# A change to a kernel

A Trainium2 kernel in Tile for eight cores. Each change is traced through the code before it is run; then its result is given, and at the end why.

## The inputs

From the reference program:

~~~python
kernel_name = 'mk_decoder_preln_d1_seqx_r2_706232'
~~~

The reference program's inputs, by name, type and shape, before any split over the cores:

~~~text
x: bfloat16 [1, 4096, 512]
ctx_1024: bfloat16 [1, 3202, 512]
L0_attn_qk_w: bfloat16 [512, 1024]
L0_attn_qk_b: bfloat16 [1024]
L0_attn_lepe_w: bfloat16 [3, 512, 512]
L0_attn_lepe_b: bfloat16 [512]
L0_xattn_Wk: bfloat16 [512, 512]
L0_xattn_Wv: bfloat16 [512, 512]
L0_xattn_bv: bfloat16 [512]
L0_xattn_Wq: bfloat16 [512, 512]
L0_xattn_bq: bfloat16 [512]
L0_xattn_Wo: bfloat16 [512, 512]
L0_xattn_bo: bfloat16 [512]
L0_ffn_w1: bfloat16 [2048, 512]
L0_ffn_b1: bfloat16 [2048]
L0_ffn_w2: bfloat16 [512, 2048]
L0_ffn_b2: bfloat16 [512]
~~~

## The kernel

This version passes the check below.

~~~python
import numpy as np
import concourse.bass as bass
import concourse.tile as tile
from concourse import mybir
BF = mybir.dt.bfloat16
I32 = mybir.dt.int32
F32 = mybir.dt.float32
AF = mybir.ActivationFunctionType
OP = mybir.AluOpType
AX = mybir.AxisListType
W8 = ("core_a", "core_b", "hbm")
N, D, H, KC = 4096, 512, 2048, 3202
R = N // 8
KT = 25
def input_shard_spec():
    return {
        "L0_ffn_w1": (W8, None),
        "L0_ffn_w2": (W8, None),
        "L0_xattn_Wk": (None, W8),
        "L0_xattn_Wo": (W8, None),
    }
def _bf(a):
    import ml_dtypes
    return np.ascontiguousarray(a).astype(ml_dtypes.bfloat16)
def _tables():
    j = np.arange(256, dtype=np.float64)
    theta = (1.0 / np.float32(10000.0) ** (j.astype(np.float32) / np.float32(256))).astype(np.float32)
    ang = (np.arange(N, dtype=np.float32)[:, None] * theta[None, :]).astype(np.float64)
    cs = np.stack([np.cos(ang), np.sin(ang)], 0)
    rk = cs.reshape(2, 8, 4, 128, 256).transpose(1, 3, 0, 2, 4)
    rq = cs.reshape(2, 8, 512, 2, 128).transpose(1, 4, 0, 3, 2)
    return _bf(rk.reshape(8, 128, 2048)), _bf(rq.reshape(8, 128, 2048))
def kernel(tc, ins, outs):
    nc = tc.nc
    out = outs[0][:]
    ins = {k: v[:] for k, v in ins.items()}
    x = ins["x"][0]
    ctx = ins["ctx_1024"][0]
    qk_w, qk_b = ins["L0_attn_qk_w"], ins["L0_attn_qk_b"]
    lepe_w, lepe_b = ins["L0_attn_lepe_w"], ins["L0_attn_lepe_b"]
    Wk, Wv, bv = ins["L0_xattn_Wk"], ins["L0_xattn_Wv"], ins["L0_xattn_bv"]
    Wq, bq = ins["L0_xattn_Wq"], ins["L0_xattn_bq"]
    Wo, bo = ins["L0_xattn_Wo"], ins["L0_xattn_bo"]
    w1, b1, w2, b2 = (ins["L0_ffn_" + k] for k in ("w1", "b1", "w2", "b2"))
    rk_np, rq_np = _tables()
    rk_d = nc.inline_tensor(rk_np, name="rope_rows")
    rq_d = nc.inline_tensor(rq_np, name="rope_cols")
    id_d = nc.inline_tensor(_bf(np.eye(128)), name="ident_bf")
    hm = np.ones((8, 2, 1), np.float32)
    hm[0, 0] = 0.0
    hm[7, 1] = 0.0
    hm_d = nc.inline_tensor(hm, name="halo_mask")
    hs = np.zeros((128, 4, 8), np.float32)
    for p in range(128):
        for tl in range(4):
            hs[p, tl, (tl % 2) * 4 + p // 32] = 1.0 / N
    hs_d = nc.inline_tensor(hs.reshape(128, 32), name="head_sel")
    GR = [list(range(8))]
    import contextlib
    with contextlib.ExitStack() as es:
        sb = es.enter_context(tc.sbuf_pool(name="sb", bufs=1))
        wk = es.enter_context(tc.sbuf_pool(name="wk", bufs=2))
        ps = es.enter_context(tc.psum_pool(name="ps", bufs=1))
        def T(shape, dt, name, **kw):
            return sb.tile(shape, dt, name=name, tag=kw.pop("tag", name), **kw)
        def P(shape, dt, tag, bufs):
            return ps.tile(shape, dt, name=tag, tag=tag, bufs=bufs)
        pid = nc.sync.partition_id()
        xt = T([128, 4, D], BF, "xt")
        halo = T([2, D], BF, "halo")
        ident = T([128, 128], BF, "ident")
        nc.scalar.preload_act_table_set("natural_log_exp_and_others")
        kbr = T([1, D], BF, "kbr")
        nc.scalar.dma_start(out=kbr[:], in_=qk_b[512:1024].unsqueeze(0))
        nc.scalar.dma_start(out=ident[:], in_=id_d[:, :])
        for h in range(2):
            nc.sync.dma_start(out=xt[:, 2 * h:2 * h + 2, :],
                              in_=x[bass.ds(pid * R + h * 256, 256), :].rearrange("(t p) d -> p t d", p=128))
        qkw = T([128, 4, 1024], BF, "qkw")
        nc.sync.dma_start(out=qkw[:, :, 512:1024], in_=qk_w[:, 512:1024].rearrange("(c p) n -> p c n", p=128))
        rk = T([128, 2, 4, 256], BF, "rk")
        rq = T([128, 2, 2, 512], BF, "rq")
        nc.sync.dma_start(out=halo[0:1, :], in_=x[bass.ds((pid * R + (N - 1)) % N, 1), :])
        nc.sync.dma_start(out=halo[1:2, :], in_=x[bass.ds((pid * R + R) % N, 1), :])
        nc.sync.dma_start(out=rk[:].rearrange("p a t j -> p (a t j)"), in_=rk_d[bass.ds(pid, 1), :, :].rearrange("o p f -> (o p) f"))
        nc.sync.dma_start(out=qkw[:, :, 0:512], in_=qk_w[:, 0:512].rearrange("(c p) n -> p c n", p=128))
        hmask = T([2, 1], F32, "hmask")
        nc.sync.dma_start(out=hmask[:], in_=hm_d[bass.ds(pid, 1), :, :].rearrange("o p f -> (o p) f"))
        vec = T([28, 128], BF, "vec")
        nc.gpsimd.dma_start(out=vec[0:16, :], in_=b1.rearrange("(t p) -> t p", p=128))
        nc.gpsimd.dma_start(out=vec[16:20, :], in_=bq.rearrange("(t p) -> t p", p=128))
        nc.gpsimd.dma_start(out=vec[20:24, :], in_=bv.rearrange("(t p) -> t p", p=128))
        for e in range(2):
            nc.gpsimd.dma_start(
                out=vec[24 + 2 * e:26 + 2 * e, :],
                in_=qk_b[0:512].rearrange("(t p e) -> e t p", p=128, e=2)[e])
        lw = T([128, 3, 4, D], BF, "lw")
        for i in range(3):
            nc.sync.dma_start(out=lw[:, i], in_=lepe_w[i].rearrange("(c p) n -> p c n", p=128))
        csh = T([100, 4, D], BF, "csh")
        nc.sync.dma_start(out=csh[:], in_=ctx[bass.ds(pid * 400, 400), :].rearrange("(j p) d -> p j d", p=100))
        nc.sync.dma_start(out=rq[:].rearrange("p a t n -> p (a t n)"), in_=rq_d[bass.ds(pid, 1), :, :].rearrange("o p f -> (o p) f"))
        Wq_s = T([128, 4, D], BF, "Wq_s")
        Wv_s = T([128, 4, D], BF, "Wv_s")
        nc.sync.dma_start(out=Wq_s[:], in_=Wq.rearrange("(c p) n -> p c n", p=128))
        Wk_s = T([128, 4, 64], BF, "Wk_s")
        nc.sync.dma_start(out=Wk_s[:], in_=Wk.rearrange("(c p) n -> p c n", p=128))
        Wo_s = T([64, D], BF, "Wo_s")
        nc.sync.dma_start(out=Wo_s[:], in_=Wo[:, :])
        nc.sync.dma_start(out=Wv_s[:], in_=Wv.rearrange("(c p) n -> p c n", p=128))
        hsel = T([128, 4, 8], F32, "hsel")
        nc.sync.dma_start(out=hsel[:].rearrange("p a b -> p (a b)"), in_=hs_d[:, :])
        lbB = T([128, D], BF, "lbB")
        nc.sync.dma_start(out=lbB[:], in_=lepe_b.unsqueeze(0).to_broadcast([128, D]))
        w1_s = T([128, 2, D], BF, "w1_s")
        nc.sync.dma_start(out=w1_s[:], in_=w1.rearrange("(j p) d -> p j d", p=128))
        w2_s = T([64, H], BF, "w2_s")
        nc.sync.dma_start(out=w2_s[:], in_=w2[:, :])
        ctNt = T([2, D], BF, "ctNt")
        nc.sync.dma_start(out=ctNt[:], in_=ctx[3200:3202, :])
        eps = T([128, 1], F32, "eps")
        nc.vector.memset(eps[:], 1e-5)
        mhalf = T([128, 1], F32, "mhalf")
        nc.vector.memset(mhalf[:], -0.5)
        mone = T([128, 1], F32, "mone")
        nc.vector.memset(mone[:], -1.0)
        ones_f = T([128, 1], F32, "ones_f")
        nc.vector.memset(ones_f[:], 1.0)
        ones_b = T([128, 128], BF, "ones_b")
        nc.vector.memset(ones_b[:], 1.0)
        shA = T([128, 258], BF, "shA")
        shL = T([128, 2], F32, "shL")
        shM = T([128, 4, 64], BF, "shM")
        gM = T([128, 4, 512], BF, "gM")
        gA = T([128, 8, 258], BF, "gA")
        gL = T([128, 8, 2], F32, "gL")
        shKV = T([128, 260], BF, "shKV")
        gKV = T([128, 8, 260], BF, "gKV")
        shB = T([128, 4, 400], BF, "shB")
        gB = T([128, 4, 3200], BF, "gB")
        shC = T([128, 4, 256], BF, "shC")
        gC = T([128, 8, 4, 256], BF, "gC")
        shD = T([128, 16, 64], BF, "shD")
        def gather(cc, dst, src, sem, pat):
            inc = cc.remote_dma_broadcast_einops(dst[:], src[:], remote_sem=sem, repeat=pat)
            cc.wait_inc(sem, inc, acquire=[dst[:]])
        def ln_stats(src, np_, nm, pool=False):
            st = wk.tile([np_, 6], F32, name=nm + "st", tag="st", bufs=4)
            nc.vector.bn_stats(out=st[:], in_=src)
            mv = wk.tile([np_, 2], F32, name=nm + "mv", tag="mv", bufs=4)
            nc.vector.bn_aggr(out=mv[:], in_=st[:])
            rs = wk.tile([np_, 1], F32, name=nm + "rs", tag="rs", bufs=4)
            lg = wk.tile([np_, 1], F32, name=nm + "lg", tag="lg", bufs=4)
            if pool:
                nc.gpsimd.tensor_add(out=lg[:], in0=mv[:, 1:2], in1=eps[0:np_, :])
                nc.gpsimd.tensor_tensor(out=rs[:], in0=lg[:], in1=mhalf[0:np_, :], op=OP.pow)
            else:
                nc.scalar.activation(out=lg[:], in_=mv[:, 1:2], func=AF.Ln, bias=eps[0:np_, :])
                nc.scalar.activation(out=rs[:], in_=lg[:], func=AF.Exp, scale=-0.5)
            return mv, rs
        def layer_norm(src, dst, np_, nm, pool=False):
            mv, rs = ln_stats(src, np_, nm, pool)
            nc.vector.tensor_scalar(out=dst, in0=src, scalar1=mv[:, 0:1], scalar2=rs[:, 0:1],
                                    op0=OP.subtract, op1=OP.mult)
        xn = T([128, 4, D], BF, "xn")
        xnT = T([128, 4, 514], BF, "xnT")
        kk = T([128, 4, 2, 256], BF, "kk")
        for t in range(4):
            layer_norm(xt[:, t, :], xn[:, t, :], 128, f"ln1_{t}")
            tp = P([128, 4, 128], BF, "t", 2)
            for c in range(4):
                nc.tensor.transpose(tp[:, c, :], xn[:, t, c * 128:(c + 1) * 128], ident[:])
            nc.scalar.copy(out=xnT[:, :, 1 + t * 128:1 + t * 128 + 128], in_=tp[:])
        for t in range(4):
            pk = P([128, D], F32, "acc", 4)
            nc.tensor.matmul(pk[:], lhsT=ones_b[0:1, :], rhs=kbr[:], start=True, stop=False)
            for c in range(4):
                nc.tensor.matmul(pk[:], lhsT=xnT[:, c, 1 + t * 128:129 + t * 128], rhs=qkw[:, c, 512:1024],
                                 start=False, stop=(c == 3))
            pke = pk[:].rearrange("p (j e) -> p e j", e=2)
            ke = wk.tile([128, 2, 256], BF, name="ke", tag="ke")
            nc.scalar.activation(out=ke[:], in_=pke, func=AF.Exp)
            nc.vector.tensor_scalar(out=ke[:], in0=ke[:], scalar1=1.0, scalar2=None, op0=OP.min)
            nc.vector.scalar_tensor_tensor(out=kk[:, t, :, :], in0=pke, scalar=1.0, in1=ke[:], op0=OP.add, op1=OP.max)
        krp = T([128, 4, 512], BF, "krp")
        for h in range(2):
            ts = slice(2 * h, 2 * h + 2)
            ke_, ko_ = kk[:, ts, 0, :], kk[:, ts, 1, :]
            cs_, sn_ = rk[:, 0, ts, :], rk[:, 1, ts, :]
            a1 = wk.tile([128, 2, 256], BF, name="a1", tag="a1", bufs=1)
            a2 = wk.tile([128, 2, 256], BF, name="a2", tag="a2", bufs=1)
            nc.gpsimd.tensor_mul(out=a2[:], in0=ko_, in1=sn_)
            nc.vector.tensor_mul(out=a1[:], in0=ke_, in1=cs_)
            nc.vector.tensor_sub(out=krp[:, ts, 0:256], in0=a1[:], in1=a2[:])
            a3 = wk.tile([128, 2, 256], BF, name="a3", tag="a3", bufs=1)
            a4 = wk.tile([128, 2, 256], BF, name="a4", tag="a4", bufs=1)
            nc.vector.tensor_mul(out=a3[:], in0=ko_, in1=cs_)
            nc.vector.tensor_mul(out=a4[:], in0=ke_, in1=sn_)
            nc.vector.tensor_add(out=krp[:, ts, 256:512], in0=a3[:], in1=a4[:])
        pkv = P([128, 4, 128], F32, "s", 2)
        for hp in range(4):
            for t in range(4):
                nc.tensor.matmul(pkv[:, hp, :], lhsT=krp[:, t, hp * 128:hp * 128 + 128],
                                 rhs=xn[:, t, hp * 128:hp * 128 + 128], start=(t == 0), stop=(t == 3))
        pkm = P([128, 4], F32, "t", 2)
        for tl in range(4):
            for t in range(4):
                nc.tensor.matmul(pkm[:, tl:tl + 1], lhsT=kk[:, t, tl // 2, (tl % 2) * 128:(tl % 2) * 128 + 128],
                                 rhs=ones_b[:, 0:1], start=(t == 0), stop=(t == 3))
        kvv = shKV[:, 0:256].rearrange("p (a b) -> p a b", a=4)
        nc.vector.tensor_copy(out=kvv[0:64], in_=pkv[0:64, :, 0:64])
        nc.scalar.copy(out=kvv[64:128], in_=pkv[64:128, :, 64:128])
        nc.vector.tensor_copy(out=shKV[:, 256:260], in_=pkm[:])
        hn = T([2, D], BF, "hn")
        mvh, rsh = ln_stats(halo[:], 2, "halo")
        rsm = T([2, 1], F32, "rsm")
        nc.vector.tensor_mul(out=rsm[:], in0=rsh[:], in1=hmask[:])
        nc.vector.tensor_scalar(out=hn[:], in0=halo[:], scalar1=mvh[:, 0:1], scalar2=rsm[:, 0:1],
                                op0=OP.subtract, op1=OP.mult)
        tp = P([128, 4, 2], BF, "t", 2)
        for c in range(4):
            nc.tensor.transpose(tp[:, c, :], hn[:, c * 128:(c + 1) * 128], ident[0:2, 0:2])
        nc.vector.tensor_copy(out=xnT[:, :, 0:1], in_=tp[:, :, 0:1])
        nc.vector.tensor_copy(out=xnT[:, :, 513:514], in_=tp[:, :, 1:2])
        vecT = T([128, 28], F32, "vecT")
        vecTb = T([128, 28], BF, "vecTb")
        tp = P([128, 28], BF, "t", 2)
        nc.tensor.transpose(tp[:], vec[:], ident[0:28, 0:28])
        nc.vector.tensor_copy(out=vecT[:], in_=tp[:])
        nc.vector.tensor_copy(out=vecTb[:], in_=tp[:])
        qb1 = T([128, 4], F32, "qb1")
        nc.vector.tensor_scalar(out=qb1[:], in0=vecT[:, 24:28], scalar1=1.0, scalar2=None, op0=OP.add)
        qT = T([128, 2, 2, R], BF, "qT")
        for e in range(2):
            for tl in range(2):
                pq = P([128, R], F32, "acc", 4)
                for c in range(4):
                    w = qkw[:, c, tl * 256:tl * 256 + 256].rearrange("p (j e) -> p e j", e=2)[:, e, :]
                    nc.tensor.matmul(pq[:], lhsT=w, rhs=xnT[:, c, 1:513], start=(c == 0), stop=(c == 3))
                bi = 2 * e + tl
                qe = wk.tile([128, R], BF, name="qe", tag="ke")
                nc.scalar.activation(out=qe[:], in_=pq[:], func=AF.Exp, bias=vecT[:, 24 + bi:25 + bi])
                nc.vector.tensor_scalar(out=qe[:], in0=qe[:], scalar1=1.0, scalar2=None, op0=OP.min)
                nc.vector.scalar_tensor_tensor(out=qT[:, e, tl, :], in0=pq[:], scalar=qb1[:, bi:bi + 1], in1=qe[:],
                                               op0=OP.add, op1=OP.max)
        qrT = T([128, 4, R], BF, "qrT", tag="csh")
        qa = T([128, 4, R], BF, "qa", tag="krp")
        qb = T([128, 4, R], BF, "qb", tag="kk")
        nc.gpsimd.tensor_mul(out=qa[:, 2:4], in0=qT[:, 1], in1=rq[:, 1])
        nc.vector.tensor_mul(out=qa[:, 0:2], in0=qT[:, 0], in1=rq[:, 0])
        nc.gpsimd.tensor_mul(out=qb[:, 2:4], in0=qT[:, 0], in1=rq[:, 1])
        nc.vector.tensor_mul(out=qb[:, 0:2], in0=qT[:, 1], in1=rq[:, 0])
        nc.vector.tensor_sub(out=qrT[:, 0:2, :], in0=qa[:, 0:2], in1=qa[:, 2:4])
        nc.vector.tensor_add(out=qrT[:, 2:4, :], in0=qb[:, 0:2], in1=qb[:, 2:4])
        kvB = T([128, 4, 128], BF, "kvB")
        nc.gpsimd.memset(kvB[:], 0.0)
        es.enter_context(tc.manual_schedule(engines={mybir.EngineType.PE}))
        pcs = {}
        xl = T([128, 4, D], F32, "xl")
        def conv(t, i0, i1):
            if i0 == 0:
                pcs[t] = P([128, D], F32, "acc", 4)
                nc.gpsimd.tensor_add(out=xl[:, t, :], in0=xt[:, t, :], in1=lbB[:])
            pc = pcs[t]
            for i in range(i0, i1):
                tap, c = divmod(i, 4)
                nc.tensor.matmul(pc[:], lhsT=xnT[:, c, t * 128 + tap:t * 128 + tap + 128], rhs=lw[:, tap, c, :],
                                 start=(i == 0), stop=(i == 11))
            if i1 == 12:
                nc.vector.tensor_tensor(out=xl[:, t, :], in0=pc[:], in1=xl[:, t, :], op=OP.add)
        def csh_tp(c):
            tp = P([128, 4, 100], BF, "t", 2)
            for j in range(4):
                nc.tensor.transpose(tp[:, j, :], csh[:, j, c * 128:c * 128 + 128], ident[0:100, 0:100])
            nc.scalar.copy(out=shB[:, c, :], in_=tp[:].rearrange("p j n -> p (j n)"))
        pM = P([128, 4, 64], F32, "s", 2)
        for c in range(4):
            for e in range(4):
                nc.tensor.matmul(pM[:, c, :], lhsT=Wq_s[:, e, c * 128:c * 128 + 128], rhs=Wk_s[:, e, :],
                                 start=(e == 0), stop=(e == 3))
        nc.scalar.copy(out=shM[:], in_=pM[:])
        csh_tp(0)
        csh_tp(1)
        conv(0, 0, 4)
        csh_tp(2)
        conv(0, 4, 8)
        csh_tp(3)
        conv(0, 8, 12)
        tp = P([128, 4, 64], BF, "t", 2)
        for c in range(4):
            nc.tensor.transpose(tp[:, c, :], Wo_s[:, c * 128:c * 128 + 128], ident[0:64, 0:64])
        WoT = T([128, 4, 64], BF, "WoT")
        nc.scalar.copy(out=WoT[:], in_=tp[:])
        def uprep():
            pU = P([128, 4 * 64 + 2], F32, "s", 2)
            for c in range(4):
                for f in range(4):
                    nc.tensor.matmul(pU[:, c * 64:c * 64 + 64], lhsT=Wv_s[:, f, c * 128:c * 128 + 128], rhs=WoT[:, f, :],
                                     start=(f == 0), stop=(f == 3))
            for i, w in enumerate((Wk_s, WoT)):
                for o in (0, 64):
                    for e in range(4):
                        v = 16 + 4 * i + e
                        nc.tensor.matmul(pU[o:o + 64, 256 + i:257 + i], lhsT=w[:, e, :], rhs=vecTb[:, v:v + 1],
                                         start=(e == 0), stop=(e == 3))
            nc.scalar.copy(out=shA[:], in_=pU[:])
        with tc.collective(replica_groups=GR, shared_outs=[t[:] for t in (gM, gA, gKV, gB)], sems=4) as cc:
            sM, sA, sKV, sB = cc.sems
            gather(cc, gKV, shKV, sKV, "R p f -> S p R f")
            gather(cc, gM, shM, sM, "R p c f -> S p c (R f)")
            gather(cc, gB, shB, sB, "R p c f -> S p c (R f)")
            conv(1, 0, 4)
            uprep()
            gather(cc, gA, shA, sA, "R p f -> S p R f")
            b_trig = cc.last_trigger
        ctN = T([128, KT, D], BF, "ctN")
        boB = T([128, D], BF, "boB", tag="halo")
        b2B = T([128, D], BF, "b2B", tag="hn")
        def late_load(**kw):
            d = nc.sync.dma_start(**kw)
            tc.add_manual_dep(d.ins, b_trig.ins.name,
                              mybir.DependencyInfo(mybir.DependencyClass.Sync, mybir.DependencyReason.DATA),
                              reason="after the sends")
        for q in range(5):
            late_load(out=ctN[:, 5 * q:5 * q + 5, :],
                      in_=ctx[640 * q:640 * q + 640, :].rearrange("(k p) d -> p k d", p=128))
        late_load(out=boB[:], in_=bo.unsqueeze(0).to_broadcast([128, D]))
        late_load(out=b2B[:], in_=b2.unsqueeze(0).to_broadcast([128, D]))
        pkvs = P([128, 260], F32, "s", 2)
        for r in range(8):
            nc.tensor.matmul(pkvs[:], lhsT=ident[:], rhs=gKV[:, r, :], start=(r == 0), stop=(r == 7))
        kvs = pkvs[:, 0:256].rearrange("p (a b) -> p a b", a=4)
        kms = T([128, 4], F32, "kms")
        nc.vector.tensor_copy(out=kms[:], in_=pkvs[:, 256:260])
        nc.scalar.mul(out=kvB[0:64, :, 0:64], in_=kvs[0:64], mul=1.0 / 64)
        nc.scalar.mul(out=kvB[64:128, :, 64:128], in_=kvs[64:128], mul=1.0 / 64)
        conv(1, 4, 8)
        kmB = T([128, 4, 8], BF, "kmB")
        nc.vector.tensor_tensor(out=kmB[:], in0=hsel[:], in1=kms[:].unsqueeze(2).to_broadcast([128, 4, 8]),
                                op=OP.mult)
        pz = P([128, 4, 8], F32, "t", 2)
        for t in range(4):
            for tl in range(4):
                nc.tensor.matmul(pz[:, t, :], lhsT=qT[:, tl // 2, tl % 2, t * 128:t * 128 + 128], rhs=kmB[:, tl, :],
                                 start=(tl == 0), stop=(tl == 3))
        zz = T([128, 4, 8], F32, "zz")
        nc.vector.tensor_scalar(out=zz[:], in0=pz[:], scalar1=1e-6, scalar2=None, op0=OP.add)
        nc.vector.reciprocal(out=zz[:], in_=zz[:])
        x1 = T([128, 4, D], F32, "x1")
        HR = 256
        x1T_ = T([128, 2, 4, HR], BF, "x1T", tag="xn")
        x1T = [x1T_[:, h] for h in range(2)]
        def attn_mm(t):
            pa = P([128, 8, 64], F32, "s", 2)
            paf = pa[:].rearrange("p h e -> p (h e)")
            for hp in range(4):
                nc.tensor.matmul(paf[:, hp * 128:hp * 128 + 128], lhsT=qrT[:, hp, t * 128:t * 128 + 128],
                                 rhs=kvB[:, hp, :], start=True, stop=True)
            return pa
        def attn_ln(t, pa):
            at = wk.tile([128, 8, 64], F32, name="at", tag="at", bufs=2)
            nc.vector.tensor_tensor(out=at[:], in0=pa[:], in1=zz[:, t, :].unsqueeze(2).to_broadcast([128, 8, 64]),
                                    op=OP.mult)
            nc.vector.tensor_add(out=x1[:, t, :], in0=at[:].rearrange("p h e -> p (h e)"), in1=xl[:, t, :])
            xb = wk.tile([128, D], BF, name="xb", tag="xb")
            layer_norm(x1[:, t, :], xb[:], 128, f"ln2_{t}")
            return xb
        def attn_tp(t, xb):
            tp = P([128, 4, 128], BF, "t", 2)
            for c in range(4):
                nc.tensor.transpose(tp[:, c, :], xb[:, c * 128:c * 128 + 128], ident[:])
            nc.scalar.copy(out=x1T[t // 2][:, :, (t % 2) * 128:(t % 2) * 128 + 128], in_=tp[:])
        pas = [attn_mm(0), attn_mm(1)]
        conv(1, 8, 12)
        xbs = [attn_ln(0, pas[0]), attn_ln(1, pas[1])]
        conv(2, 0, 12)
        pas.append(attn_mm(2))
        ctTt = T([128, 4, 2], BF, "ctTt")
        tp = P([128, 4, 2], BF, "t", 2)
        for c in range(4):
            nc.tensor.transpose(tp[:, c, :], ctNt[:, c * 128:c * 128 + 128], ident[0:2, 0:2])
        nc.scalar.copy(out=ctTt[:], in_=tp[:])
        attn_tp(0, xbs[0])
        conv(3, 0, 4)
        attn_tp(1, xbs[1])
        conv(3, 4, 12)
        pas.append(attn_mm(3))
        xbs += [attn_ln(2, pas[2]), attn_ln(3, pas[3])]
        al1 = T([128, 2], F32, "al1")
        def w1_sign():
            nc.vector.tensor_reduce(out=al1[:], in_=w1_s[:], axis=AX.X, op=OP.add, apply_absolute_value=True)
            nc.vector.tensor_scalar(out=shL[:], in0=al1[:], scalar1=1.0 / D, scalar2=None, op0=OP.mult)
            nc.scalar.sign(out=w1_s[:], in_=w1_s[:])
        def w1_tp(c):
            tp = P([128, 2, 128], BF, "t", 2)
            for j in range(2):
                nc.tensor.transpose(tp[:, j, :], w1_s[:, j, c * 128:c * 128 + 128], ident[:])
            nc.vector.tensor_copy(out=shC[:, c, :], in_=tp[:].rearrange("p j n -> p (j n)"))
        al2 = T([64, 1], F32, "al2")
        def w2_scale():
            nc.vector.tensor_reduce(out=al2[:], in_=w2_s[:], axis=AX.X, op=OP.add, apply_absolute_value=True)
            nc.vector.tensor_scalar(out=al2[:], in0=al2[:], scalar1=1.0 / H, scalar2=None, op0=OP.mult)
            nc.scalar.sign(out=w2_s[:], in_=w2_s[:])
            nc.vector.tensor_scalar(out=w2_s[:], in0=w2_s[:], scalar1=al2[:, 0:1], scalar2=None, op0=OP.mult)
        def w2_tp(g):
            tp = P([128, 8, 64], BF, "t", 2)
            for i in range(8):
                ht = 8 * g + i
                nc.tensor.transpose(tp[:, i, :], w2_s[:, ht * 128:ht * 128 + 128], ident[0:64, 0:64])
            nc.vector.tensor_copy(out=shD[:, 8 * g:8 * g + 8, :], in_=tp[:])
        cq = T([128, 4], F32, "cq")
        gA2 = gA[:, :, 256].rearrange("p (t s) -> p s t", s=2)
        for s_ in range(2):
            nc.scalar.copy(out=cq[s_ * 64:s_ * 64 + 64, :], in_=gA2[s_ * 64:s_ * 64 + 64, s_, :])
        gU = gA[:, :, 0:256].rearrange("p r (c n) -> p r c n", c=4)
        bvo = T([128, D], F32, "bvo", tag="w1_s")
        SC = 1.0 / float(np.sqrt(512.0))
        qpT_ = T([128, 2] + [4, HR], BF, "qpT", tag="rk")
        qpT = [qpT_[:, h] for h in range(2)]
        prb = [[T([128, 8, 2, HR], BF, f"pr{h}a", tag=("lw", "qkw")[h]), T([128, 5, 2, HR], BF, f"pr{h}b")] for h in range(2)]
        lsum_ = T([128, 2, 2, HR], F32, "lsum", tag="Wq_s")
        lsum = [lsum_[:, h] for h in range(2)]
        rl = T([128, 4], F32, "rl")
        lok = T([128, 4], BF, "lok")
        co_ = T([128, 2] + [4, HR], BF, "co", tag="Wv_s")
        co = [co_[:, h] for h in range(2)]
        x2 = T([128, 4, D], F32, "x2", tag="xl")
        x2T_ = T([128, 2] + [4, HR], BF, "x2T", tag="xnT")
        x2T = [x2T_[:, h] for h in range(2)]
        def qproj(h):
            for tl in range(4):
                pq = P([128, HR], F32, "s", 2)
                for c in range(4):
                    nc.tensor.matmul(pq[:], lhsT=gM[:, c, tl * 128:tl * 128 + 128], rhs=x1T[h][:, c, :],
                                     start=(c == 0), stop=(c == 3))
                nc.scalar.activation(out=qpT[h][:, tl, :], in_=pq[:], func=AF.Identity, bias=cq[:, tl:tl + 1])
        def pr(h, kp):
            return prb[h][0][:, kp] if kp < 8 else prb[h][1][:, kp - 8]
        def keys(kt):
            return 128 if kt < KT else 2
        def cross(h, inject):
            lag = 3 - h
            pv = [P([128, HR], F32, "acc", 4) for _ in range(4)]
            def pv_mm(kp):
                for kt in (2 * kp, 2 * kp + 1):
                    kn = keys(kt)
                    for dt in range(4):
                        l = ctN[:, kt, dt * 128:dt * 128 + 128] if kt < KT else ctNt[:, dt * 128:dt * 128 + 128]
                        nc.tensor.matmul(pv[dt][:], lhsT=l, rhs=pr(h, kp)[0:kn, kt % 2, :], start=(kt == 0), stop=(kt == KT))
            for kp in range(13):
                sp = P([128, 2, HR], F32, "s", 2)
                for kt in (2 * kp, 2 * kp + 1):
                    kn = keys(kt)
                    for c in range(4):
                        l = gB[:, c, kt * 128:kt * 128 + 128] if kt < KT else ctTt[:, c, :]
                        nc.tensor.matmul(sp[0:kn, kt % 2, :], lhsT=l, rhs=qpT[h][:, c, :], start=(c == 0), stop=(c == 3))
                p = pr(h, kp)
                if kp < 12:
                    nc.scalar.activation(out=p, in_=sp[:], func=AF.Exp, scale=SC)
                    if kp == 0:
                        nc.vector.tensor_copy(out=lsum[h], in_=p)
                    else:
                        nc.vector.tensor_add(out=lsum[h], in0=lsum[h], in1=p)
                else:
                    nc.scalar.activation(out=p[:, 0], in_=sp[:, 0], func=AF.Exp, scale=SC)
                    nc.scalar.activation(out=p[0:2, 1], in_=sp[0:2, 1], func=AF.Exp, scale=SC)
                    nc.vector.tensor_add(out=lsum[h][:, 0], in0=lsum[h][:, 0], in1=p[:, 0])
                    nc.vector.tensor_add(out=lsum[h][0:2, 1], in0=lsum[h][0:2, 1], in1=p[0:2, 1])
                if kp >= lag:
                    pv_mm(kp - lag)
                if kp in inject:
                    inject[kp]()
            for kp in range(13 - lag, 13):
                pv_mm(kp)
            pl = P([128, 2], F32, "t", 2)
            for t in range(2):
                for i in range(2):
                    nc.tensor.matmul(pl[:, t:t + 1], lhsT=lsum[h][:, i, t * 128:t * 128 + 128], rhs=ones_f[:],
                                     start=(i == 0), stop=(i == 1))
            hs_ = slice(2 * h, 2 * h + 2)
            nc.vector.reciprocal(out=rl[:, hs_], in_=pl[:])
            nc.vector.tensor_scalar(out=lok[:, hs_], in0=pl[:], scalar1=1e-16, scalar2=None, op0=OP.is_gt)
            nc.vector.scalar_tensor_tensor(out=lok[:, hs_], in0=pl[:], scalar=1e24, in1=lok[:, hs_],
                                           op0=OP.is_lt, op1=OP.mult)
            for dt in range(4):
                eng = nc.scalar.copy if dt % 2 else nc.vector.tensor_copy
                eng(out=co[h][:, dt, :], in_=pv[dt][:])
        def oproj_mm(t, tag="s", bufs=2):
            h, o = t // 2, (t % 2) * 128
            pu = P([128, 8, 64], F32, tag, bufs)
            for c in range(4):
                nc.tensor.matmul(pu[:], lhsT=co[h][:, c, o:o + 128], rhs=gU[:, :, c, :], start=(c == 0), stop=(c == 3))
            nc.vector.scalar_tensor_tensor(out=x2[:, t, :], in0=pu[:].rearrange("p r n -> p (r n)"), scalar=rl[:, t:t + 1],
                                           in1=x1[:, t, :], op0=OP.mult, op1=OP.add)
            xb = wk.tile([128, D], BF, name="xb", tag="xb")
            layer_norm(x2[:, t, :], xb[:], 128, f"ln3_{t}", pool=True)
            nc.gpsimd.tensor_add(out=x2[:, t, :], in0=x2[:, t, :], in1=b2B[:])
            return xb
        def oproj_tp(t, xb):
            h, o = t // 2, (t % 2) * 128
            tp = P([128, 4, 128], BF, *(("t", 2) if t < 2 else ("acc", 4)))
            for c in range(4):
                nc.tensor.transpose(tp[:, c, :], xb[:, c * 128:c * 128 + 128], ident[:])
            nc.vector.tensor_copy(out=x2T[h][:, :, o:o + 128], in_=tp[:])
        def add_bvo():
            dg = T([64, 8, 64], BF, "dg", tag="Wo_s")
            nc.vector.tensor_tensor(out=dg[:], in0=ident[0:64, 0:64].unsqueeze(1).to_broadcast([64, 8, 64]),
                                    in1=gA[0:64, :, 257:258].to_broadcast([64, 8, 64]), op=OP.mult)
            pbv = P([128, 8, 64], F32, "t", 2)
            nc.tensor.matmul(pbv[:], lhsT=ones_b[0:64, :], rhs=dg[:], start=True, stop=True)
            nc.vector.tensor_tensor(out=bvo[:], in0=pbv[:].rearrange("p r n -> p (r n)"), in1=boB[:], op=OP.add)
            for t in range(4):
                nc.gpsimd.tensor_add(out=x1[:, t, :], in0=x1[:, t, :], in1=bvo[:])
        def send_c():
            with tc.collective(replica_groups=GR, shared_outs=[gC[:], gL[:]], sems=2) as cc:
                gather(cc, gC, shC, cc.sems[0], "R p c f -> S p R c f")
                gather(cc, gL, shL, cc.sems[1], "R p f -> S p R f")
        late = {}
        def later(key, fn):
            late[key] = fn()
        qproj(0)
        def steps(*fns):
            return lambda: [f() for f in fns]
        cross(0, {0: lambda: attn_tp(2, xbs[2]), 1: lambda: attn_tp(3, xbs[3]), 2: w1_sign, 3: lambda: w1_tp(0),
                  4: lambda: w1_tp(1), 5: lambda: w1_tp(2), 6: steps(lambda: w1_tp(3), send_c), 7: w2_scale,
                  8: lambda: w2_tp(0), 9: lambda: w2_tp(1), 10: add_bvo, 11: lambda: qproj(1)})
        cross(1, {1: lambda: later(0, lambda: oproj_mm(0)), 2: lambda: later(1, lambda: oproj_mm(1)),
                  4: lambda: oproj_tp(0, late[0]), 5: lambda: oproj_tp(1, late[1])})
        flag = T([1, 1], I32, "flag")
        flf = T([1, 1], F32, "flf")
        def count_good():
            pfl = P([1, 4], F32, "acc", 4)
            nc.tensor.matmul(pfl[:], lhsT=ones_b[:, 0:1], rhs=lok[:], start=True, stop=True)
            nc.vector.tensor_reduce(out=flf[:], in_=pfl[:], axis=AX.X, op=OP.add)
            nc.vector.tensor_copy(out=flag[:], in_=flf[:])
        gD = T([128, 8, 16, 64], BF, "gD", tag="gB")
        with tc.collective(replica_groups=GR, shared_outs=[gD[:]], sems=1) as cc:
            gather(cc, gD, shD, cc.sems[0], "R p c f -> S p R c f")
        obt = T([128, 4, D], BF, "obt", tag="rq")
        hTt = [T([128, 16, HR], BF, f"hT{h}", tag=("lw", "qkw")[h]) for h in range(2)]
        def ffn1(h, inject):
            for ht in range(16):
                r, j = divmod(ht, 2)
                ph = P([128, HR], F32, "st"[ht % 2], 2)
                for c in range(4):
                    nc.tensor.matmul(ph[:], lhsT=gC[:, r, c, j * 128:j * 128 + 128], rhs=x2T[h][:, c, :],
                                     start=(c == 0), stop=(c == 3))
                nc.scalar.activation(out=hTt[h][:, ht, :], in_=ph[:], func=AF.Gelu,
                                     scale=gL[:, r, j:j + 1], bias=vecT[:, ht:ht + 1])
                if ht in inject:
                    inject[ht]()
        def guarded():
            m_ = T([128, 4], F32, "m_")
            l_ = T([128, 4], F32, "l_")
            ac = T([128, 4, D], F32, "ac", tag="ctN")
            nc.vector.memset(m_[:], -3e38)
            nc.vector.memset(l_[:], 0.0)
            nc.vector.memset(ac[:], 0.0)
            ct2 = T([128, 2, D], BF, "ct2", tag="pr1b")
            ct, ctT = ct2[:, 0], ct2[:, 1].rearrange("p (c k) -> p c k", c=4)
            def block(ctile, ctt, kn):
                for t in range(4):
                    h, o = t // 2, (t % 2) * 128
                    sp = P([128, 128], F32, "s", 2)
                    for c in range(4):
                        nc.tensor.matmul(sp[:, 0:kn], lhsT=qpT[h][:, c, o:o + 128], rhs=ctt[:, c, 0:kn],
                                         start=(c == 0), stop=(c == 3))
                    mx = wk.tile([128, 4], F32, name="mx", tag="mx")
                    nc.vector.tensor_reduce(out=mx[:, 0:1], in_=sp[:, 0:kn], axis=AX.X, op=OP.max)
                    nc.vector.tensor_max(mx[:, 1:2], mx[:, 0:1], m_[:, t:t + 1])
                    nc.vector.tensor_scalar(out=mx[:, 2:3], in0=mx[:, 1:2], scalar1=-SC, scalar2=None, op0=OP.mult)
                    nc.scalar.activation(out=mx[:, 3:4], in_=m_[:, t:t + 1], func=AF.Exp, scale=SC, bias=mx[:, 2:3])
                    nc.vector.tensor_copy(out=m_[:, t:t + 1], in_=mx[:, 1:2])
                    pe = wk.tile([128, 128], BF, name="pe", tag="pe")
                    rs = wk.tile([128, 1], F32, name="prs", tag="prs")
                    nc.scalar.activation(out=pe[:, 0:kn], in_=sp[:, 0:kn], func=AF.Exp, scale=SC, bias=mx[:, 2:3],
                                         accum_out=rs[:])
                    nc.vector.scalar_tensor_tensor(out=l_[:, t:t + 1], in0=l_[:, t:t + 1], scalar=mx[:, 3:4],
                                                   in1=rs[:], op0=OP.mult, op1=OP.add)
                    tp = P([128, 128], BF, "t", 2)
                    nc.tensor.transpose(tp[0:kn, :], pe[:, 0:kn], ident[:])
                    pT = wk.tile([128, 128], BF, name="pT", tag="pT")
                    nc.vector.tensor_copy(out=pT[0:kn, :], in_=tp[0:kn, :])
                    pv = P([128, D], F32, "acc", 4)
                    nc.tensor.matmul(pv[:], lhsT=pT[0:kn, :], rhs=ctile[0:kn, :], start=True, stop=True)
                    nc.vector.scalar_tensor_tensor(out=ac[:, t, :], in0=ac[:, t, :], scalar=mx[:, 3:4],
                                                   in1=pv[:], op0=OP.mult, op1=OP.add)
            block(ctNt, ctTt, 2)
            with tc.For_i(0, KT * 128, 128) as i:
                nc.sync.dma_start(out=ct, in_=ctx[bass.ds(i, 128), :])
                tp = P([128, 4, 128], BF, "t", 2)
                for c in range(4):
                    nc.tensor.transpose(tp[:, c, :], ct[:, c * 128:c * 128 + 128], ident[:])
                nc.vector.tensor_copy(out=ctT, in_=tp[:])
                block(ct, ctT, 128)
            nc.vector.reciprocal(out=l_[:], in_=l_[:])
            nc.vector.memset(rl[:], 1.0)
            for t in range(4):
                h, o = t // 2, (t % 2) * 128
                xb = wk.tile([128, D], BF, name="xb", tag="xb")
                nc.vector.tensor_scalar(out=xb[:], in0=ac[:, t, :], scalar1=l_[:, t:t + 1], scalar2=None, op0=OP.mult)
                tp = P([128, 4, 128], BF, "t", 2)
                for c in range(4):
                    nc.tensor.transpose(tp[:, c, :], xb[:, c * 128:c * 128 + 128], ident[:])
                nc.vector.tensor_copy(out=co[h][:, :, o:o + 128], in_=tp[:])
            for t in range(4):
                oproj_tp(t, oproj_mm(t))
            ffn1(0, {})
        ffn1(0, {3: lambda: later(2, lambda: oproj_mm(2, "acc", 4)), 4: lambda: later(3, lambda: oproj_mm(3, "acc", 4)),
                 5: count_good, 12: lambda: oproj_tp(2, late[2]), 14: lambda: oproj_tp(3, late[3])})
        good = nc.values_load(flag[0:1, 0:1], min_val=0, max_val=512,
                              skip_runtime_bounds_check_because="a count of 512 zeros and ones")
        with tc.If(good != 512):
            guarded()
        evA = T([128, 3, 8, D], BF, "evA", tag="ctN")
        evB = T([128, 8, D], BF, "evB", tag="x1")
        ev = [evA[:, 0], evA[:, 1], evA[:, 2], evB[:]]
        with tc.collective(replica_groups=GR, shared_outs=[evA[:], evB[:]], sems=4) as cc:
            for t in range(4):
                h, o = t // 2, (t % 2) * 128
                if t == 2:
                    ffn1(1, {})
                po = P([128, 8, 64], F32, "acc", 4)
                for ht in range(16):
                    nc.tensor.matmul(po[:], lhsT=hTt[h][:, ht, o:o + 128], rhs=gD[:, :, ht, :],
                                     start=(ht == 0), stop=(ht == 15))
                ob = obt[:, t, :]
                nc.vector.tensor_tensor(out=ob, in0=po[:].rearrange("p r n -> p (r n)"), in1=x2[:, t, :], op=OP.add)
                inc = cc.remote_dma_broadcast_einops(ev[t], ob, remote_sem=cc.sems[t], repeat="R p f -> S p R f")
                cc.wait_inc(cc.sems[t], inc, acquire=[ev[t]])
                ov = out[0].rearrange("(r t p) d -> t p r d", r=8, p=128)[t]
                nc.sync.dma_start(out=ov, in_=ev[t])
~~~

## The check

Each version is built for the chip and then run in the instruction-level simulator with its race detector on. The run must end, and the outputs must be finite and agree with the reference within bounds. A version can fail by a data race, a semaphore race, a deadlock, NaN or inf, wrong values, a read of memory that it has not written, or a refusal by the build. The simulator fills memory that was never written with NaN and refuses most reads of bytes that still belong to an earlier tile. Tile gives a tile its slot at its first write; tiles of one tag take their slots in the order in which the code first writes them, while other ready work may be reordered; a deadlock over slots is found when the kernel is built. The race detector takes semaphore waits and drains, with what follows from them, as order. Queue order serves between TensorE's matmuls and transposes, except in the row-tile case below; on another engine it does not order a compute instruction's write after an earlier compute instruction's read, whatever the distance. It also counts as data races, when nothing orders them, two engines on one PSUM bank and 32-partition quadrant, reads included; two matmuls from different row tiles of one tiling mode into one bank and quadrant; and two Pool instructions in which different Q7 cores both read or both write the same 16 partitions, the cores being counted from each operand's start partition. A wait on an engine's compute instruction covers its earlier compute instructions. Most reads of SBUF or PSUM bytes last written under another tensor's name are refused, padding included.

## Change 1, to the kernel above

~~~diff
--- before.py
+++ after.py
@@ -254,7 +254,7 @@
         nc.vector.tensor_add(out=qrT[:, 2:4, :], in0=qb[:, 0:2], in1=qb[:, 2:4])
         kvB = T([128, 4, 128], BF, "kvB")
         nc.gpsimd.memset(kvB[:], 0.0)
-        es.enter_context(tc.manual_schedule(engines={mybir.EngineType.PE}))
+        es.enter_context(tc.manual_schedule(engines={mybir.EngineType.PE, mybir.EngineType.DVE, mybir.EngineType.Activation}))
         pcs = {}
         xl = T([128, 4, D], F32, "xl")
         def conv(t, i0, i1):
@@ -357,14 +357,22 @@
                 nc.tensor.matmul(paf[:, hp * 128:hp * 128 + 128], lhsT=qrT[:, hp, t * 128:t * 128 + 128],
                                  rhs=kvB[:, hp, :], start=True, stop=True)
             return pa
-        def attn_ln(t, pa):
-            at = wk.tile([128, 8, 64], F32, name="at", tag="at", bufs=2)
-            nc.vector.tensor_tensor(out=at[:], in0=pa[:], in1=zz[:, t, :].unsqueeze(2).to_broadcast([128, 8, 64]),
-                                    op=OP.mult)
-            nc.vector.tensor_add(out=x1[:, t, :], in0=at[:].rearrange("p h e -> p (h e)"), in1=xl[:, t, :])
-            xb = wk.tile([128, D], BF, name="xb", tag="xb")
-            layer_norm(x1[:, t, :], xb[:], 128, f"ln2_{t}")
-            return xb
+        def attn_ln(ts):
+            ats, rsv, xbv = {}, {}, []
+            for t in ts:
+                ats[t] = wk.tile([128, 8, 64], F32, name="at", tag="at", bufs=2)
+                nc.vector.tensor_tensor(out=ats[t][:], in0=pas[t][:],
+                                        in1=zz[:, t, :].unsqueeze(2).to_broadcast([128, 8, 64]), op=OP.mult)
+            for t in ts:
+                nc.vector.tensor_add(out=x1[:, t, :], in0=ats[t][:].rearrange("p h e -> p (h e)"), in1=xl[:, t, :])
+                rsv[t] = ln_stats(x1[:, t, :], 128, f"ln2_{t}")
+            for t in ts:
+                mv, rs = rsv[t]
+                xb = wk.tile([128, D], BF, name="xb", tag="xb")
+                nc.vector.tensor_scalar(out=xb[:], in0=x1[:, t, :], scalar1=mv[:, 0:1], scalar2=rs[:, 0:1],
+                                        op0=OP.subtract, op1=OP.mult)
+                xbv.append(xb)
+            return xbv
         def attn_tp(t, xb):
             tp = P([128, 4, 128], BF, "t", 2)
             for c in range(4):
@@ -372,7 +380,7 @@
             nc.scalar.copy(out=x1T[t // 2][:, :, (t % 2) * 128:(t % 2) * 128 + 128], in_=tp[:])
         pas = [attn_mm(0), attn_mm(1)]
         conv(1, 8, 12)
-        xbs = [attn_ln(0, pas[0]), attn_ln(1, pas[1])]
+        xbs = attn_ln((0, 1))
         conv(2, 0, 12)
         pas.append(attn_mm(2))
         ctTt = T([128, 4, 2], BF, "ctTt")
@@ -385,7 +393,6 @@
         attn_tp(1, xbs[1])
         conv(3, 4, 12)
         pas.append(attn_mm(3))
-        xbs += [attn_ln(2, pas[2]), attn_ln(3, pas[3])]
         al1 = T([128, 2], F32, "al1")
         def w1_sign():
             nc.vector.tensor_reduce(out=al1[:], in_=w1_s[:], axis=AX.X, op=OP.add, apply_absolute_value=True)
@@ -521,7 +528,7 @@
         qproj(0)
         def steps(*fns):
             return lambda: [f() for f in fns]
-        cross(0, {0: lambda: attn_tp(2, xbs[2]), 1: lambda: attn_tp(3, xbs[3]), 2: w1_sign, 3: lambda: w1_tp(0),
+        cross(0, {0: lambda: xbs.extend(attn_ln((2, 3))), 1: lambda: attn_tp(2, xbs[2]), 2: steps(lambda: attn_tp(3, xbs[3]), w1_sign), 3: lambda: w1_tp(0),
                   4: lambda: w1_tp(1), 5: lambda: w1_tp(2), 6: steps(lambda: w1_tp(3), send_c), 7: w2_scale,
                   8: lambda: w2_tp(0), 9: lambda: w2_tp(1), 10: add_bvo, 11: lambda: qproj(1)})
         cross(1, {1: lambda: later(0, lambda: oproj_mm(0)), 2: lambda: later(1, lambda: oproj_mm(1)),
~~~

### Trace

1. Hunks, in order.
   - Hunk 1: `tc.manual_schedule(engines={PE, DVE, Activation})` replaces PE alone. From that line on, three engines keep the order of the code.
   - Hunk 2: `attn_ln` takes a tuple of tiles and works in three passes: multiply out of `pas[t]`; add plus `ln_stats`; then the `xb` write. Tags touched: `at` (2), `st`/`mv`/`rs`/`lg` (4 each), `xb` (2). It reads PSUM tag `s`.
   - Hunk 3: `xbs = attn_ln((0, 1))`, at the same place as before.
   - Hunk 4: the call for tiles 2 and 3 after `pas.append(attn_mm(3))` is removed.
   - Hunk 5: that call becomes inject 0 of `cross(0, ...)`. `attn_tp(2)` moves to kp 1, and `attn_tp(3)` moves to kp 2 in front of `w1_sign`.

2. Hunk 1, alone. Does fixed order on DVE and Activation stop anything ahead of the attention?
   - The Activation order there is: copy to `shM`, the four `csh_tp` copies, the `WoT` copy, the `uprep` copy, then the two `nc.scalar.mul` into `kvB`. Each waits for PE work written before it, or for `gKV`, whose gather is issued earlier in the code.
   - The DVE order is: the conv(0) add, `kms`, `kmB`, `zz`, the conv(1) add. Each has its producer earlier in the code.
   - For PSUM tag `s`, the sequence is `pM`, `pU`, `pkvs`, `pa0`, `pa1`. `pM` and `pU` are read by Activation copies written right after them. `pkvs` is read by `kms` and the two muls. All these readers are written before the tile that takes their slot over. No cycle here.

3. Hunk 2 on tiles (0, 1).
   - `pas` holds two tiles by the time of the call, so `pas[0]` and `pas[1]` exist. `pas` and `zz` are found when the function runs, after both are bound.
   - Two `at` tiles fill two slots. Both are read by the second pass before any third `at` is written.
   - Each `ln_stats` call takes one `st`, `mv`, `rs` and `lg`. Two calls stay within four slots, and `mv` and `rs` are read in pass three.
   - `xl[:, 1, :]` needs the DVE add of `conv(1, 8, 12)`, which is written before `attn_ln((0, 1))`. This closes.
   - Each DVE instruction has at most one PSUM tensor input (`pas[t]`; `zz` is SBUF), as the Trainium skill's PSUM page requires.

4. Tag `s` across the middle section, both slots by hand.
   - `attn_mm(0)` and `attn_mm(1)` fill both slots. `attn_ln((0, 1))` reads both on DVE.
   - `attn_mm(2)` takes the slot of `pa0`, and `attn_mm(3)` the slot of `pa1`. Their readers are already in the code, so both matmul sets can run.
   - `ctTt` and `attn_tp` use tag `t`, and conv uses `acc`. Nothing else takes `s` in between.
   - After `attn_mm(3)`, both `s` slots hold `pa2` and `pa3`. Their only readers are the multiplies `in0=pas[t][:]` in `attn_ln((2, 3))`, which now come later.

5. What is written between `attn_mm(3)` and that call?
   - `qproj(0)`: `pq = P([128, HR], F32, "s", 2)`, four times, each followed by an Identity activation into `qpT[0]`.
   - `cross(0)` at kp 0: `sp = P([128, 2, HR], F32, "s", 2)`, eight score matmuls on `qpT[0]`, then `nc.scalar.activation(out=p, ...)`, then `nc.vector.tensor_copy(out=lsum[h], in_=p)`. Only after that does `if kp in inject: inject[kp]()` run.
   - Question: can the first `pq` get a slot before `attn_ln((2, 3))` has run? With two slots held by `pa2` and `pa3`, it needs the release of `pa2`, which depends on all its accessors, including the DVE multiply of t = 2.

6. Can that DVE multiply run early? In data terms it can: it needs only `pas[2]` and `zz`. Before the change DVE was free to be reordered. After hunk 1 it keeps code order, so the multiply stands behind the `lsum` copy of kp 0. The chain:
   - the first `pq` matmul on PE waits for the slot of `pa2`;
   - that slot waits for the DVE multiply of t = 2;
   - the multiply stands behind `tensor_copy(out=lsum[0], in_=p)` on DVE;
   - the copy reads `p`, written by the Exp of kp 0 on Activation;
   - the Exp reads `sp`, written by score matmuls on PE, which read `qpT[0]`;
   - `qpT[0]` comes from activations reading the `pq` tiles, the first of which is still waiting for a slot.

   The chain closes on itself. PE is also in fixed order, so the score matmuls cannot pass the first `pq` either.

7. Could another path break the cycle?
   - A third slot of `s`: `bufs` is 2 at each call of tag `s` shown up to there.
   - `pa2` held by a different tag: `pa = P([128, 8, 64], F32, "s", 2)` says no.
   - A DVE position of `attn_ln` ahead of the copy: the lambda is called only by `inject[kp]()`, below the `lsum` branch in the loop body, and `qproj(0)` itself precedes `cross(0)`.
   - A late claim by `pq`: a tile gets its slot at its first write, which is its first matmul, and that is exactly the waiting instruction.

   None breaks it.

8. Remaining places, briefly.
   - `xb` for tiles 2 and 3 needs the slots of tiles 0 and 1, released by `attn_tp(0)` and `attn_tp(1)`, written earlier. No cycle.
   - `attn_tp(2)` at kp 1 and `attn_tp(3)` at kp 2 fill `x1T[1]`, first read by `qproj(1)` at kp 11. In order.
   - `add_bvo` changes `x1` at kp 10, after the reads in `attn_ln`.
   - `xbs.extend(...)` runs before `xbs[2]` is looked up at kp 1.

9. Weighing. Steps 5 to 7 give a cycle that does not depend on timing: two slots of `s`, both held, with their readers pinned behind work that needs a third tile of the tag. It comes from hunks 1, 4 and 5 together. No other fault was found, and a cycle over slots is met when the kernel is built, ahead of any simulated value or race. The forecast is a deadlock over the slots of PSUM tag `s`, at the first matmul of `qproj(0)`.

Verdict before the run: it deadlocks (chance of passing: 3 in 100).

### Result

The version deadlocked.

~~~text
concourse.bass_interp.DeadlockException: Deadlock detected!
Tile s_700 (needed by I-701, InstMatmult from kernel.py::441) is waiting for a slot of tag 's' (without tag= or offset=, a tile's tag is its name) of pool 'ps' (bufs=2); all of that tag's slots are held by s_639, s_678.
If the tiles on a line above must be live at the same time, raise bufs= for their tag or give some of them another tag.
Core 0, ins I-702, InstMatmult from kernel.py::441 deadlocked waiting for instruction I-701, InstMatmult from kernel.py::441 to start in instruction I-702
Core 0, ins I-703, InstMatmult from kernel.py::441 deadlocked waiting for instruction I-702, InstMatmult from kernel.py::441 to start in instruction I-703
Core 0, ins I-705, InstActivation from kernel.py::443 deadlocked waiting for instruction I-704, InstMatmult from kernel.py::441 to complete in instruction I-705
Core 0, ins I-709, InstMatmult from kernel.py::441 deadlocked waiting for instruction I-701, InstMatmult from kernels/tile
~~~

## Trying a fix

Step 6 found it: `s_700`, the first `qproj(0)` tile of I-701, waits while `s_639` and `s_678`, by its account `pa2` and `pa3`, hold both slots. A repair must read both before `qproj(0)`; moving only the multiplies keeps the deferred statistics.

~~~diff
--- before.py
+++ after.py
@@ -358,10 +358,12 @@
                                  rhs=kvB[:, hp, :], start=True, stop=True)
             return pa
-        def attn_ln(ts):
-            ats, rsv, xbv = {}, {}, []
+        ats = {}
+        def attn_mul(ts):
             for t in ts:
                 ats[t] = wk.tile([128, 8, 64], F32, name="at", tag="at", bufs=2)
                 nc.vector.tensor_tensor(out=ats[t][:], in0=pas[t][:],
                                         in1=zz[:, t, :].unsqueeze(2).to_broadcast([128, 8, 64]), op=OP.mult)
+        def attn_ln(ts):
+            rsv, xbv = {}, []
             for t in ts:
                 nc.vector.tensor_add(out=x1[:, t, :], in0=ats[t][:].rearrange("p h e -> p (h e)"), in1=xl[:, t, :])
@@ -381,4 +383,5 @@
         pas = [attn_mm(0), attn_mm(1)]
         conv(1, 8, 12)
+        attn_mul((0, 1))
         xbs = attn_ln((0, 1))
         conv(2, 0, 12)
@@ -394,4 +397,5 @@
         conv(3, 4, 12)
         pas.append(attn_mm(3))
+        attn_mul((2, 3))
         al1 = T([128, 2], F32, "al1")
         def w1_sign():
~~~

Both `s` slots are released by DVE multiplies written before `qproj(0)`, so its first matmul can start. The two `at` tiles now stay live through kp 0; their slots were freed by the adds of tiles 0 and 1, and no other `at` is written. The SBUF total is unchanged. The main risk is a second fault under fixed DVE and Activation order, in the later phases or inside `guarded`; a walk through their tags found none. Chance of passing: 86 in 100.

The patched version passed the check.

The pass bears out the cause: with the four multiplies in `attn_mul`, the rest of the kernel also builds and runs under fixed DVE and Activation order, though the patched version was not run on a chip. The patch cures the fault for the check. The try's "must read both" asks for more than the cycle does: by the code, the multiply of tile 2 alone, written before `qproj(0)`, would free one slot, through which the four `pq` tiles and the `sp` tile of kp 0 can pass in turn. That version was not run. The patch gives up deferring the multiplies of tiles 2 and 3 into kp 0; their adds, statistics and `xb` writes stay there. The code shows no other place to mend.

## Why change 1 failed

The rule is Tile's: a slot is freed only when its tile's accessors have run, and an engine in `manual_schedule` cannot move a later reader forward. In the passing kernel `xbs += [attn_ln(2, pas[2]), attn_ln(3, pas[3])]` stood before `qproj(0)`, and DVE was not held to code order.

On a chip. The build stops while the instructions are being ordered, so no program exists and nothing reaches a chip.

The trace in hindsight. The forecast was right, by the right cause. Steps 5 and 6 decided it, and the message fits step 9's "at the first matmul of `qproj(0)`".

Recounted: four `pq` tiles per `qproj`, eight score matmuls at kp 0 (two `kt` by four `c`), two `at` tiles per call, and two of the four `st`, `mv`, `rs` and `lg` slots per call. All stand.

Step 9's "comes from hunks 1, 4 and 5 together" was not run with one hunk left out. Step 8's places for `xb`, `x1T[1]` and `x1` lie beyond the stop, so the failing run does not test them; the patched version keeps them and passed. No second fault showed.

To carry over. When an engine is put under `manual_schedule` and a reader of a tile, in PSUM or SBUF, moves later in the code, count the slots of its tag that are still held at the new place. Check that the work which this engine must do ahead of that reader does not depend on a new tile of the tag that can get a slot only after that reader has run.
